# A change to a kernel

A Trainium2 kernel in Tile for eight cores. Each change is traced through the code before it is run; then its result is given, and at the end why.

## The inputs

From the reference program:

~~~python
kernel_name = 'mk_perceiver_d1_seqx_r2_fb670f'
~~~

The reference program's inputs, by name, type and shape, before any split over the cores:

~~~text
x: bfloat16 [8, 64, 512]
ctx_1024: bfloat16 [8, 1601, 512]
L0_xattn_Wq: bfloat16 [512, 512]
L0_xattn_bq: bfloat16 [512]
L0_xattn_Wk: bfloat16 [512, 512]
L0_xattn_bk: bfloat16 [512]
L0_xattn_Wv: bfloat16 [512, 512]
L0_xattn_bv: bfloat16 [512]
L0_attn_Wq: bfloat16 [512, 512]
L0_attn_Wk: bfloat16 [512, 512]
L0_attn_Wv: bfloat16 [512, 512]
L0_attn_gq: bfloat16 [32]
L0_attn_gk: bfloat16 [32]
L0_attn_Wo: bfloat16 [512, 512]
L0_attn_bo: bfloat16 [512]
L0_attn_ln_w: bfloat16 [512]
L0_attn_ln_b: bfloat16 [512]
L0_ffn_gate_w: bfloat16 [8, 512]
L0_ffn_w_gate: bfloat16 [8, 256, 512]
L0_ffn_w_up: bfloat16 [8, 256, 512]
L0_ffn_w_down: bfloat16 [8, 512, 256]
~~~

## The kernel

This version passes the check below.

~~~python
import numpy as np
import concourse.tile as tile
from concourse import mybir
BF = mybir.dt.bfloat16
F32 = mybir.dt.float32
ACT = mybir.ActivationFunctionType
ALU = mybir.AluOpType
AX = mybir.AxisListType
_ALL = ("core_a", "core_b", "hbm")
D = 512
T = 64
LN_EPS = 1e-5
SCALE = 1.0 / float(np.sqrt(512.0))
GROUPS = [list(range(8))]
W = (7, 0, 0, 0, 0, 0, 2, 0, 5)
LN_EXP = "natural_log_exp_and_others"
def input_shard_spec():
    return {
        "x": (_ALL, None, None),
        "ctx_1024": (_ALL, None, None),
        "L0_ffn_w_gate": (_ALL, None, None),
        "L0_ffn_w_up": (_ALL, None, None),
        "L0_ffn_w_down": (_ALL, None, None),
    }
def kernel(tc: tile.TileContext, ins: dict, outs: list) -> None:
    nc = tc.nc
    PE, DVE, SC, GP, SP = nc.tensor, nc.vector, nc.scalar, nc.gpsimd, nc.sync
    mm = PE.matmul
    x_d = ins["x"][0]
    ctx_d = ins["ctx_1024"][0]
    with (
        tc.sbuf_pool(name="w", bufs=1) as wp,
        tc.sbuf_pool(name="s", bufs=1) as sp,
    ):
        xgu = [wp.tile([128, 8, 2, D], BF, name="xgu%d" % u) for u in range(2)]
        xwd = [wp.tile([128, 8, n], BF, name="xwd%d" % i) for i, n in enumerate((D, 256, 256))]
        fin = sp.tile([128, 8, 256], BF, name="fin")
        EN = mybir.EngineType
        with (
            tc.collective(
                replica_groups=GROUPS, shared_outs=[xgu[0][:], xgu[1][:], xwd[0][:], xwd[1][:], xwd[2][:], fin[:]], sems=9, entry_for_body_only=False
            ) as cc,
            tc.manual_schedule(engines={EN.PE, EN.DVE, EN.Activation, EN.SP, EN.Pool}),
        ):
            SC.preload_act_table_set(LN_EXP)
            wz = wp.tile([128, 512], BF, name="wz")
            DVE.memset(wz[:], 0.0)
            identt = wp.tile([128, 128], BF, name="ident")
            ident = identt[:]
            GP.memset(ident, 0.0)
            GP.affine_select(
                out=ident, in_=ident, compare_op=ALU.not_equal, fill=1.0, base=0, pattern=[[-1, 128]], channel_multiplier=1
            )
            x_sb = wp.tile([T, D], BF, name="x_sb")
            def wload(key, name):
                t = wp.tile([128, 4, D], BF, name=name)
                SP.dma_start(out=t[:], in_=ins[key][:, :].rearrange("(c p) e -> p c e", p=128))
                return t
            wk_x = wload("L0_xattn_Wk", "wk_x")
            SP.dma_start(out=x_sb[:], in_=x_d)
            bq = wp.tile([1, D], BF, name="row_bq")
            SC.dma_start(out=bq[:], in_=ins["L0_xattn_bq"][:].unsqueeze(0))
            wq_x = wload("L0_xattn_Wq", "wq_x")
            ctxN = wp.tile([128, 12, D], BF, name="ctxN")
            ctx_v = ctx_d[0:1536, :].rearrange("(p j) d -> p j d", j=12)
            ctxL = wp.tile([34, 2, D], BF, name="ctxL")
            for g in range(2):
                SP.dma_start(out=ctxN[:, 4 * g : 4 * g + 4, :], in_=ctx_v[:, 4 * g : 4 * g + 4, :])
            SP.dma_start(out=ctxL[:, 0, :], in_=ctx_d[1536:1570, :])
            SP.dma_start(out=ctxL[:, 1, :], in_=ctx_d[1567:1601, :])
            SP.dma_start(out=ctxN[:, 8:12, :], in_=ctx_v[:, 8:12, :])
            wv_x = wload("L0_xattn_Wv", "wv_x")
            wg_n = wp.tile([128, 2, D], BF, name="wg_n")
            SP.dma_start(out=wg_n[:], in_=ins["L0_ffn_w_gate"][0].rearrange("(c p) h -> p c h", p=128))
            wu_n = wp.tile([128, 2, D], BF, name="wu_n")
            SP.dma_start(out=wu_n[:], in_=ins["L0_ffn_w_up"][0].rearrange("(c p) h -> p c h", p=128))
            wq_a = wload("L0_attn_Wq", "wq_a")
            wk_a = wload("L0_attn_Wk", "wk_a")
            wd_n = wp.tile([128, 4, 256], BF, name="wd_n")
            SP.dma_start(out=wd_n[:], in_=ins["L0_ffn_w_down"][0].rearrange("(c p) i -> p c i", p=128))
            gw_n = wp.tile([8, D], BF, name="gw_n")
            SP.dma_start(out=gw_n[:], in_=ins["L0_ffn_gate_w"][:, :])
            wv_a = wload("L0_attn_Wv", "wv_a")
            wo_a = wload("L0_attn_Wo", "wo_a")
            lnr = wp.tile([16, 128], BF, name="lnr")
            for n, key in enumerate(("L0_attn_ln_b", "L0_attn_ln_w", "L0_xattn_bv", "L0_attn_bo")):
                GP.dma_start(out=lnr[4 * n : 4 * n + 4, :], in_=ins[key][:].rearrange("(c p) -> c p", p=128))
            gqk = wp.tile([32, 2], BF, name="gqk")
            GP.dma_start(out=gqk[:, 0:1], in_=ins["L0_attn_gq"][:].unsqueeze(1))
            GP.dma_start(out=gqk[:, 1:2], in_=ins["L0_attn_gk"][:].unsqueeze(1))
            swapt = wp.tile([128, 128], BF, name="swap")
            swap = swapt[:]
            blkt = wp.tile([128, 128], BF, name="blk")
            blk = blkt[:]
            stackt = wp.tile([128, 64], BF, name="stack")
            stack = stackt[:]
            rankt = wp.tile([128, 8], F32, name="rankw")
            rankw = rankt[:]
            tgtt = wp.tile([128, 4], F32, name="tgt")
            tgt = tgtt[:]
            id64 = ident[0:T, 0:T]
            id8 = ident[0:8, 0:8]
            def const(shape, dt, val, name, eng=DVE):
                t = wp.tile(shape, dt, name=name)
                eng.memset(t[:], val)
                return t
            epsc = const([128, 1], F32, LN_EPS, "epsc")
            eps2 = const([128, 1], F32, LN_EPS * LN_EPS, "eps2")
            mrow = const([128, 8], F32, 0.0, "mrow")
            lb = const([128, 1], F32, 10.0 * float(np.log(2.0)), "lb")
            sbias = const([128, 1], F32, -15.0 * 0.29514, "sbias")
            mhalf = const([128, 1], F32, -0.5, "mhalf")
            ones1 = const([1, T], BF, 1.0, "ones1")
            onesM = const([128, 128], BF, 1.0 / 512.0, "onesM")
            neg1 = const([1, 34], BF, 0.0, "neg1", GP)
            GP.memset(neg1[:, 0:3], -60000.0)
            E = const([128, 4, 128], BF, 0.0, "E", GP)
            ET = wp.tile([128, 4, 128], BF, name="ET")
            gwT = wp.tile([128, 4, 8], BF, name="gwT")
            for j in range(8):
                DVE.memset(rankt[:, j : j + 1], 8.0 - j)
            for j in range(4):
                for h in range(2):
                    DVE.memset(tgtt[64 * h : 64 * h + 64, j : j + 1], 8.0 - 2.0 * j - h)
            DVE.memset(blkt[:], 0.0)
            for j in range(4):
                DVE.memset(blkt[32 * j : 32 * j + 32, 32 * j : 32 * j + 32], 1.0)
            DVE.tensor_tensor(stackt[:], ident[:, 0:64], ident[:, 64:128], op=ALU.add)
            for h in range(2):
                DVE.tensor_copy(swapt[:, 64 * h : 64 * h + 64], ident[:, 64 - 64 * h : 128 - 64 * h])
            lnb = wp.tile([128, 4], BF, name="lnb")
            wv_c = wp.tile([128, 4, D], BF, name="wv_c")
            wo_c = wp.tile([128, 4, D], BF, name="wo_c")
            scrap2 = [wp.tile([128, D], BF, name="scrap2%d" % i) for i in range(4)]
            scrap = wp.tile([128, D], BF, name="scrap")
            def row_mean(w, n, eng=None):
                p = w.shape[0]
                if eng is not None:
                    eng.tensor_scalar(
                        scrap2[n % 4][0:p, :], w, 1.0 / 512.0, 0.0, op0=ALU.mult, op1=ALU.add, accum_out=mrow[0:p, n : n + 1]
                    )
                    return
                SC.activation(scrap[0:p, :], w, ACT.Copy, scale=1.0 / 512.0, accum_out=mrow[0:p, n : n + 1])
            def centre(out, w, n, eng):
                p = w.shape[0]
                eng.tensor_scalar(out, w, mrow[0:p, n : n + 1], None, op0=ALU.subtract)
            def evac(out, in_, eng):
                if eng == "v":
                    return DVE.tensor_copy(out, in_)
                return SC.copy(out, in_)
            wgu = wp.tile([128, 4, D], BF, name="wgu")
            wd0 = wp.tile([128, D], BF, name="wd0")
            wd1 = wp.tile([128, 2, 256], BF, name="wd1")
            wd = [wd0[:], wd1[:, 0, :], wd1[:, 1, :]]
            with (
                tc.psum_pool(name="t1", bufs=3) as ptr,
                tc.psum_pool(name="a1", bufs=1) as pa,
                tc.psum_pool(name="b1", bufs=1) as pb,
            ):
                junk = pb.tile([128, D], F32, name="junk")
                def warm(n, cols=512):
                    for _ in range(n):
                        mm(junk[:, 0:cols], wz[:, 0:128], wz[:, 0:cols], start=True, stop=True)
                warm(W[0])
                wkT = wp.tile([128, 4, D], BF, name="wkT")
                wkp = []
                for ep in range(2):
                    ps = ptr.tile([128, 2, 4, 128], BF, name="tr")
                    wkp.append(ps)
                    for e2 in range(2):
                        for dc in range(4):
                            e = 2 * ep + e2
                            PE.transpose(ps[:, e2, dc, :], wk_x[:, dc, e * 128 : (e + 1) * 128], ident)
                st = sp.tile([T, 6], F32, name="ln0_st")
                mv0 = sp.tile([T, 2], F32, name="ln0_mv")
                DVE.bn_stats(out=st[:], in_=x_sb[:])
                DVE.bn_aggr(out=mv0[:], in_=st[:])
                r0 = sp.tile([T, 1], F32, name="r0")
                SC.activation(r0[:], mv0[:, 1:2], ACT.Ln, bias=epsc[0:T, :])
                SC.activation(r0[:], r0[:], ACT.Exp, scale=-0.5)
                x0c = sp.tile([T, D], BF, name="x0c")
                DVE.tensor_scalar(x0c[:], x_sb[:], mv0[:, 0:1], None, op0=ALU.subtract)
                xtp = pa.tile([128, 4, T], BF, name="a")
                for c in range(4):
                    PE.transpose(xtp[:, c, :], x0c[:, c * 128 : (c + 1) * 128], id64)
                xT = sp.tile([128, 4, T], BF, name="xT")
                xn = sp.tile([T, D], BF, name="xn")
                DVE.tensor_scalar(xn[:], x_sb[:], mv0[:, 0:1], r0[:], op0=ALU.subtract, op1=ALU.mult)
                evac(wkT[:, 0:2, :], wkp[0][:].rearrange("p a b c -> p a (b c)"), "s")
                evac(xT[:], xtp[:], "s")
                evac(wkT[:, 2:4, :], wkp[1][:].rearrange("p a b c -> p a (b c)"), "v")
                warm(W[1])
                ps = ptr.tile([128, 4, T], BF, name="tr")
                for c in range(4):
                    PE.transpose(ps[:, c, :], xn[:, c * 128 : (c + 1) * 128], id64)
                xnT = sp.tile([128, 4, T], BF, name="xnT")
                evac(xnT[:], ps[:], "v")
                NB = (512, 290)
                ctxT = [wp.tile([128, 4, 2, NB[g]], BF, name="ctxT%d" % g) for g in range(2)]
                m16 = sp.tile([128, 2], BF, name="m16")
                nm = sp.tile([128, 2], F32, name="nm")
                lsum = sp.tile([128, 2], F32, name="lsum")
                O = [sp.tile([128, D], BF, name="O%d" % g) for g in range(2)]
                swg = sp.tile([128, 2, T], BF, name="swg")
                wgt = sp.tile([128, 2], F32, name="wgt")
                P = [sp.tile([128, NB[g]], BF, name="P%d" % g) for g in range(2)]
                PT = [sp.tile([128, 4 - g, 128], BF, name="PT%d" % g) for g in range(2)]
                Ls = {}
                opss = {}
                def ctx_tr(g, jj, eng):
                    j0 = 8 * g + 2 * jj
                    ps = ptr.tile([128, 2, 4, 128], BF, name="tr")
                    for j in range(2):
                        for dc in range(4):
                            PE.transpose(ps[:, j, dc, :], ctxN[:, j0 + j, dc * 128 : (dc + 1) * 128], ident)
                    h, p0 = (jj // 2, (jj % 2) * 256) if g == 0 else (jj, 0)
                    dst = ctxT[g][:, :, h, p0 : p0 + 256].rearrange("p c (j s) -> p j c s", j=2)
                    evac(dst, ps[:], eng)
                qps = pa.tile([128, 4, T], F32, name="a")
                for m in range(4):
                    sl = slice(m * 128, (m + 1) * 128)
                    for k in range(4):
                        mm(qps[:, m, :], wq_x[:, k, sl], xnT[:, k, :], start=m == 0 and k == 0, stop=False)
                for m in range(4):
                    mm(qps[:, m, :], bq[:, m * 128 : (m + 1) * 128], ones1[:], start=False, stop=m == 3)
                qT = sp.tile([128, 4, T], BF, name="qT")
                evac(qT[:], qps[:], "v")
                ctx_tr(0, 0, "s")
                q2ps = pa.tile([128, 4, T], F32, name="a")
                warm(W[2], 256)
                for k in range(4):
                    for m in range(4):
                        sl = slice(m * 128, (m + 1) * 128)
                        mm(
                            q2ps[:, m, :], wkT[:, k, sl], qT[:, k, :], start=k == 0 and m == 0, stop=k == 3 and m == 3
                        )
                q2T = sp.tile([128, 4, T], BF, name="q2T")
                evac(q2T[:], q2ps[:], "v")
                def tail_tr(eng):
                    ps = ptr.tile([128, 2, 4, 34], BF, name="tr")
                    for h in range(2):
                        for dc in range(4):
                            PE.transpose(ps[:, h, dc, :], ctxL[:, h, dc * 128 : (dc + 1) * 128], ident[0:34, 0:34])
                    evac(ctxT[1][:, :, :, 256:290].rearrange("p c h s -> p h c s"), ps[:], eng)
                def logits(g):
                    n = NB[g]
                    L = pb.tile([128, D], F32, name="L%d" % g)
                    Ls[g] = L
                    for k in range(4):
                        for h in range(2):
                            tail = g == 1 and h == 1
                            mm(
                                L[64 * h : 64 * h + 64, 0:n],
                                q2T[:, k, :],
                                ctxT[g][:, k, h, :],
                                start=k == 0,
                                stop=k == 3 and not tail,
                            )
                            if tail and k == 3:
                                mm(L[64:128, 256:290], ones1[:], neg1[:], start=False, stop=True)
                def soft(g):
                    L = Ls[g][:, 0 : NB[g]]
                    DVE.tensor_reduce(m16[:, g : g + 1], L, axis=AX.X, op=ALU.max)
                    DVE.tensor_single_scalar(nm[:, g : g + 1], m16[:, g : g + 1], -SCALE, op=ALU.mult)
                    SC.activation(
                        P[g][:], L, ACT.Exp, bias=nm[:, g : g + 1], scale=SCALE, accum_out=lsum[:, g : g + 1]
                    )
                def ptrans(g):
                    nj, nf = 4 - g, NB[g] // 128
                    ps = pb.tile([128, nj, 128], BF, name="junk") if g else ptr.tile([128, nj, 128], BF, name="tr")
                    for j in range(nf):
                        PE.transpose(ps[:, j, :], P[g][:, j * 128 : (j + 1) * 128], ident)
                    if g == 1:
                        PE.transpose(ps[0:34, 2, :], P[1][:, 256:290], ident)
                        DVE.tensor_copy(PT[1][0:34, 2, :], ps[0:34, 2, :])
                    DVE.tensor_copy(PT[g][:, 0:nf, :], ps[:, 0:nf, :])
                def pv(g, halves):
                    nj, w = 4 - g, D // halves
                    opss[g] = [
                        pb.tile([128, w], F32, name="O0p" if g == 0 else "L%d" % u) for u in range(halves)
                    ]
                    for u in range(halves):
                        for j in range(nj):
                            for h in range(2):
                                cs = slice(u * w, (u + 1) * w)
                                if g == 0:
                                    lhs, rhs = PT[0][:, j, 64 * h : 64 * h + 64], ctxN[:, 4 * h + j, cs]
                                elif j < 2:
                                    lhs, rhs = PT[1][:, j, 64 * h : 64 * h + 64], ctxN[:, 8 + 2 * h + j, cs]
                                else:
                                    lhs, rhs = PT[1][0:34, 2, 64 * h : 64 * h + 64], ctxL[:, h, cs]
                                mm(
                                    opss[g][u][64 * h : 64 * h + 64, :], lhs, rhs, start=j == 0, stop=j == nj - 1
                                )
                ctx_tr(0, 1, "v")
                ctx_tr(0, 2, "s")
                tail_tr("v")
                ctx_tr(0, 3, "v")
                lps = pa.tile([128, 16], BF, name="a")
                PE.transpose(lps[:], lnr[:], ident[0:16, 0:16])
                lnc = wp.tile([128, 4], F32, name="lnc")
                DVE.tensor_copy(lnc[:], lps[:, 4:8])
                DVE.tensor_copy(lnb[:], lps[:, 0:4])
                bcb = wp.tile([128, 8], BF, name="bcb")
                DVE.tensor_copy(bcb[:], lps[:, 8:16])
                ctx_tr(1, 0, "v")
                ctx_tr(1, 1, "v")
                R4 = wp.tile([32, 4, 32], BF, name="R4")
                GP.tensor_copy(R4[:], ident[0:32, 0:32].unsqueeze(1).to_broadcast([32, 4, 32]))
                Jf = wp.tile([128, 128], F32, name="Jf")
                GP.tensor_tensor(Jf[:], ident, swap, op=ALU.add)
                logits(0)
                logits(1)
                def wgu_tr(n):
                    w = (wg_n, wu_n)[n]
                    ps = ptr.tile([128, 4, 2, 128], BF, name="tr")
                    for hc in range(4):
                        for ic in range(2):
                            PE.transpose(ps[:, hc, ic, :], w[:, ic, hc * 128 : (hc + 1) * 128], ident)
                    return lambda: evac(
                        wgu[:, :, n * 256 : (n + 1) * 256], ps[:].rearrange("p a b c -> p a (b c)"), "s"
                    )
                ev0 = wgu_tr(0)
                ev1 = wgu_tr(1)
                row_mean(wv_x[:, 0, :], 0)
                row_mean(wv_x[:, 1, :], 1)
                soft(0)
                soft(1)
                mx = sp.tile([128, 1], BF, name="mx")
                DVE.tensor_tensor(mx[:], m16[:, 0:1], m16[:, 1:2], op=ALU.max)
                oth = pa.tile([128, 16], F32, name="a")
                mm(oth[:, 2:4], R4[:].rearrange("p a b -> p (a b)"), gqk[:], start=True, stop=True)
                mm(oth[:, 8:16], onesM[:], bcb[:], start=True, stop=True)
                mm(oth[:, 0:1], swap, mx[:], start=True, stop=True)
                Mx = sp.tile([128, 1], F32, name="Mx")
                DVE.tensor_tensor(Mx[:], oth[:, 0:1], mx[:], op=ALU.max)
                nM = sp.tile([128, 1], F32, name="nM")
                DVE.tensor_single_scalar(nM[:], Mx[:], -SCALE, op=ALU.mult)
                ah = sp.tile([128, 2], F32, name="ah")
                SC.activation(ah[:], m16[:], ACT.Exp, bias=nM[:], scale=SCALE)
                gqk32 = wp.tile([128, 2], F32, name="gqk32")
                DVE.tensor_copy(gqk32[:], oth[:, 2:4])
                bm = wp.tile([128, 2], F32, name="bm")
                DVE.tensor_reduce(bm[:], oth[:, 8:16].rearrange("p (n c) -> p n c", n=2), axis=AX.X, op=ALU.add)
                bcol = wp.tile([128, 2, 4], F32, name="bcol")
                GP.tensor_tensor(
                    bcol[:],
                    bcb[:].rearrange("p (n c) -> p n c", n=2),
                    bm[:].unsqueeze(2).to_broadcast([128, 2, 4]),
                    op=ALU.subtract,
                )
                xTb = sp.tile([128, 4, T], BF, name="xTb")
                GP.tensor_tensor(xTb[:], xT[:], bcol[:, 0, :].unsqueeze(2).to_broadcast([128, 4, T]), op=ALU.add)
                GQ = wp.tile([128, 128], BF, name="GQ")
                GP.tensor_scalar(GQ[:], blk, gqk32[:, 0:1], None, op0=ALU.mult)
                mv0b = sp.tile([T, 1], BF, name="mv0b")
                GP.tensor_copy(mv0b[:], mv0[:, 0:1])
                bms = wp.tile([128, 1], F32, name="bms")
                GP.tensor_tensor(bms[:], bm[:, 0:1], bm[:, 1:2], op=ALU.add)
                mrb = wp.tile([128, 8], BF, name="mrb")
                GK = wp.tile([128, 4], BF, name="GK")
                GP.tensor_scalar(
                    GK[:], blk.rearrange("p (j d) -> p j d", j=4)[:, :, 0], gqk32[:, 1:2], None, op0=ALU.mult
                )
                ptrans(0)
                ptrans(1)
                al = sp.tile([128, 2], F32, name="al")
                DVE.tensor_tensor(al[:], ah[:], lsum[:], op=ALU.mult)
                ev0()
                ev1()
                pv(0, 1)
                lt = pa.tile([128, 2], F32, name="a")
                mm(lt[:], Jf[:], al[:], start=True, stop=True)
                row_mean(wv_x[:, 2, :], 2, DVE)
                row_mean(wv_x[:, 3, :], 3, DVE)
                GP.tensor_copy(mrb[:, 0:4], mrow[:, 0:4])
                pv(1, 2)
                SC.copy(O[0][:], opss[0][0][:])
                lr = sp.tile([128, 1], F32, name="lr")
                DVE.tensor_reduce(lr[:], lt[:], axis=AX.X, op=ALU.add)
                centre(wv_c[:, 0, :], wv_x[:, 0, :], 0, DVE)
                DVE.reciprocal(lr[:], lr[:])
                centre(wv_c[:, 1, :], wv_x[:, 1, :], 1, DVE)
                DVE.tensor_scalar(wgt[:], ah[:], lr[:], None, op0=ALU.mult)
                evac(O[1][:, 0:256], opss[1][0][:], "s")
                for g in range(2):
                    DVE.tensor_scalar(swg[:, g, :], stack, wgt[:, g : g + 1], None, op0=ALU.mult)
                evac(O[1][:, 256:512], opss[1][1][:], "s")
                centre(wv_c[:, 2, :], wv_x[:, 2, :], 2, DVE)
                centre(wv_c[:, 3, :], wv_x[:, 3, :], 3, DVE)
                x1p = []
                def x1_own(u):
                    t = pb.tile([128, 2, T], F32, name="O0p" if u == 0 else "L1")
                    x1p.append(t)
                    mm(t[:], ident, xTb[:, 2 * u : 2 * u + 2, :], start=True, stop=False)
                x1_own(0)
                bps = pb.tile([128, 8], F32, name="junk")
                for k in range(4):
                    for h in range(2):
                        for n in range(2):
                            for a in range(2):
                                i, c = 4 * h + 2 * n + a, 2 * a + h
                                mm(
                                    bps[:, i : i + 1],
                                    (wq_a, wk_a)[n][:, k, c * 128 : (c + 1) * 128],
                                    lnb[:, k : k + 1],
                                    start=k == 0 and i == 0,
                                    stop=k == 3 and i == 7,
                                )
                SC.copy(E[:].rearrange("p g (a c) -> p g a c", a=2)[:, :, :, 0], bps[:].rearrange("p (g a) -> p g a", a=2))
                oT = sp.tile([128, 4, T], BF, name="oT")
                for u in range(2):
                    otp = pa.tile([128, 2, T], F32, name="a") if u else ptr.tile([128, 2, T], F32, name="tr")
                    for c in range(2):
                        for g in range(2):
                            cc_ = 2 * u + c
                            mm(
                                otp[:, c, :],
                                O[g][:, cc_ * 128 : (cc_ + 1) * 128],
                                swg[:, g, :],
                                start=g == 0 and c == 0,
                                stop=g == 1 and c == 1,
                            )
                    evac(oT[:, 2 * u : 2 * u + 2, :], otp[:], "v")
                x1_own(1)
                etp = ptr.tile([128, 544], BF, name="tr")
                for c in range(4):
                    PE.transpose(etp[:, 512 + 8 * c : 520 + 8 * c], gw_n[:, c * 128 : (c + 1) * 128], id8)
                for g in range(4):
                    PE.transpose(etp[:, 128 * g : 128 * g + 128], E[:, g, :], ident)
                evac(ET[:].rearrange("p g c -> p (g c)"), etp[:, 0:512], "s")
                evac(gwT[:].rearrange("p a b -> p (a b)"), etp[:, 512:544], "s")
                for u, ks in ((0, (0, 1)), (1, (0, 1)), (0, (2, 3)), (1, (2, 3))):
                    for k in ks:
                        for m in range(2):
                            sl = slice((2 * u + m) * 128, (2 * u + m + 1) * 128)
                            mm(x1p[u][:, m, :], wv_c[:, k, sl], oT[:, k, :], start=False, stop=k == 3 and m == 1)
                xs = sp.tile([128, 4, T], BF, name="xs")
                x1sq = sp.tile([128, 4, T], BF, name="x1sq")
                xcb = sp.tile([128, 4, T], BF, name="xcb")
                for u in range(2):
                    hs = slice(2 * u, 2 * u + 2)
                    DVE.tensor_tensor(
                        xs[:, hs, :], x1p[u][:], lnc[:, hs].unsqueeze(2).to_broadcast([128, 2, T]), op=ALU.mult
                    )
                    SC.activation(x1sq[:, hs, :], x1p[u][:], ACT.Square)
                xco = sp.tile([128, 4, T], BF, name="xco")
                for u in range(2):
                    evac(xcb[:, 2 * u : 2 * u + 2, :], x1p[u][:], "v")
                for u in range(2):
                    hs = slice(2 * u, 2 * u + 2)
                    DVE.tensor_tensor(
                        xco[:, hs, :], x1p[u][:], bcol[:, 1, hs].unsqueeze(2).to_broadcast([128, 2, T]), op=ALU.add
                    )
            for u in range(2):
                inc_gu = cc.remote_dma_broadcast_einops(
                    xgu[u][:], wgu[:, 2 * u : 2 * u + 2, :], remote_sem=cc.sems[5 * u], repeat="R p k f -> S p R k f"
                )
                cc.wait_inc(cc.sems[5 * u], inc_gu, acquire=[xgu[u][:]])
            with (
                tc.psum_pool(name="t2", bufs=2) as ptr,
                tc.psum_pool(name="a2", bufs=2) as pa,
                tc.psum_pool(name="b2", bufs=1) as pb,
            ):
                def warm(n, dst):
                    for _ in range(n):
                        mm(dst, wz[:, 0:128], wz[:, 0 : dst.shape[1]], start=True, stop=True)
                epx = ptr.tile([128, T + 1], F32, name="tr")
                eps_ = epx[:, 0:T]
                qkp = [pa.tile([128, 2, 2, T], F32, name="a") for _ in range(2)]
                def qk_main(a, ns=(0, 1)):
                    for n in ns:
                        for h in range(2):
                            sl = slice((2 * a + h) * 128, (2 * a + h + 1) * 128)
                            for k in range(4):
                                first = h == 0 and n == 0 and k == 0
                                mm(
                                    qkp[a][:, h, n, :], (wq_a, wk_a)[n][:, k, sl], xs[:, k, :], start=first, stop=False
                                )
                qk_main(0, (0,))
                for k in range(4):
                    mm(eps_, onesM[:], x1sq[:, k, :], start=k == 0, stop=k == 3)
                qk_main(0, (1,))
                qk_main(1)
                lv = sp.tile([128, T], F32, name="lv")
                SC.activation(lv[:], eps_, ACT.Ln, scale=1.0 + LN_EPS, bias=eps2[:])
                sd = sp.tile([128, T], BF, name="sd")
                SC.activation(sd[:], lv[:], ACT.Exp, scale=0.5)
                vq = sp.tile([128, T], F32, name="vq")
                DVE.tensor_scalar(vq[:], eps_, 1.0 + LN_EPS, LN_EPS * LN_EPS, op0=ALU.mult, op1=ALU.add)
                for a in range(2):
                    for h in range(2):
                        for n in range(2):
                            mm(
                                qkp[a][:, h, n, :],
                                ET[64 * a : 64 * a + 64, 2 * h + n, :],
                                sd[64 * a : 64 * a + 64, :],
                                start=False,
                                stop=h == 1 and n == 1,
                            )
                for h in range(2):
                    hm = epx[64 * h : 64 * h + 64, T : T + 1]
                    mm(hm, id64, mv0b[:], start=True, stop=False)
                    for k in range(4):
                        mm(hm, oT[:, k, :], mrb[:, k : k + 1], start=False, stop=k == 3)
                for k in (2, 3):
                    row_mean(wo_a[:, k, :], 4 + k, DVE)
                    centre(wo_c[:, k, :], wo_a[:, k, :], 4 + k, GP)
                row_mean(wo_a[:, 0, :], 4, DVE)
                row_mean(wo_a[:, 1, :], 5, DVE)
                m1 = sp.tile([128, 1], F32, name="m1")
                DVE.tensor_tensor(m1[:], epx[:, T : T + 1], bms[:], op=ALU.add)
                centre(wo_c[:, 0, :], wo_a[:, 0, :], 4, GP)
                flat = [qkp[a][:].rearrange("p a b c -> p (a b c)") for a in range(2)]
                sqs = [sp.tile([128, 4 * T], BF, name="sq%d" % a) for a in range(2)]
                rv = sp.tile([128, T], F32, name="rv")
                for a in range(2):
                    SC.activation(sqs[a][:], flat[a], ACT.Square)
                SC.activation(rv[:], eps_, ACT.Ln, bias=epsc[:])
                SC.activation(rv[:], rv[:], ACT.Exp, scale=-0.5)
                rns = []
                qks = []
                for a in range(2):
                    ssp = ptr.tile([128, 4 * T], F32, name="tr")
                    warm(W[4 + a], ssp[:])
                    mm(ssp[:], blk, sqs[a][:], start=True, stop=True)
                    rn = sp.tile([128, 4 * T], F32, name="rn%d" % a)
                    rns.append(rn)
                    DVE.scalar_tensor_tensor(
                        rn[:].rearrange("p (a t) -> p a t", a=4),
                        vq[:].unsqueeze(1).to_broadcast([128, 4, T]),
                        1e-24,
                        ssp[:].rearrange("p (a t) -> p a t", a=4),
                        op0=ALU.mult,
                        op1=ALU.max,
                    )
                for a in range(2):
                    SC.activation(rns[a][:], rns[a][:], ACT.Ln, scale=float(2.0**20))
                for a in range(2):
                    SC.activation(rns[a][:], rns[a][:], ACT.Exp, scale=-0.5, bias=lb[:])
                xv = sp.tile([128, 4, T], BF, name="xv")
                DVE.tensor_tensor(xv[:], xcb[:], rv[:].unsqueeze(1).to_broadcast([128, 4, T]), op=ALU.mult)
                def norm(a):
                    qk = sp.tile([128, 2, 2, T], BF, name="qk%d" % a)
                    DVE.tensor_tensor(qk[:].rearrange("p a b c -> p (a b c)"), flat[a], rns[a][:], op=ALU.mult)
                    qks.append(qk)
                wdp = pb.tile([128, 2, 4, 128], BF, name="big")
                for hc in range(4):
                    for ic in range(2):
                        PE.transpose(wdp[:, ic, hc, :], wd_n[:, hc, ic * 128 : (ic + 1) * 128], ident)
                evac(wd0[:], wdp[:, 0].rearrange("p b c -> p (b c)"), "v")
                for q in range(2):
                    evac(
                        wd1[:, q].rearrange("p (c f) -> p c f", c=2),
                        wdp[:, 1].rearrange("p (c q) f -> p c q f", c=2)[:, :, q, :],
                        "v",
                    )
                big = pb.tile([128, 4, D], F32, name="big")
                norm(0)
                norm(1)
                for i, n in enumerate((1, 2, 8)):
                    inc_wd = cc.remote_dma_broadcast_einops(
                        xwd[i][:], wd[i], remote_sem=cc.sems[n], repeat="R p f -> S p R f"
                    )
                    cc.wait_inc(cc.sems[n], inc_wd, acquire=[xwd[i][:]])
                vpx = ptr.tile([128, 257], F32, name="tr")
                vps = vpx[:, 0:256]
                warm(W[6], vps)
                wv4 = wv_a[:].rearrange("p k (a b f) -> p k b a f", a=2, b=2)
                for k in range(4):
                    for h in range(2):
                        mm(
                            vps[64 * h : 64 * h + 64, :].rearrange("p (a f) -> p a f", a=2),
                            xv[:, k, :],
                            wv4[:, k, h],
                            start=k == 0,
                            stop=k == 3,
                        )
                gkq = ptr.tile([128, D], F32, name="tr")
                warm(W[7], gkq[:, 0:256])
                gq = sp.tile([128, 4, T], F32, name="gq")
                gk = sp.tile([128, 8], F32, name="gk")
                vg = sp.tile([128, 8, 32], BF, name="vg")
                rs = sp.tile([128, 2, 4, T], BF, name="rs")
                def align(a):
                    for h in range(2):
                        for j in range(4):
                            pr = slice(32 * j, 32 * j + 32)
                            mm(
                                big[64 * h : 64 * h + 64, j, a * T : (a + 1) * T],
                                qks[a][pr, h, 1, :],
                                qks[a][pr, h, 0, :],
                                start=True,
                                stop=True,
                                tile_position=(32 * j, 64 * h),
                            )
                def sig(a):
                    SC.activation(rs[:, a], big[:, :, a * T : (a + 1) * T], ACT.Sigmoid, bias=sbias[:], scale=15.0)
                def gates(a):
                    for h in range(2):
                        mm(
                            gkq[64 * h : 64 * h + 64, 256 + 4 * a : 260 + 4 * a],
                            qks[a][:, h, 1, :],
                            GK[:],
                            start=True,
                            stop=True,
                        )
                    mm(
                        gkq[:, 128 * a : 128 * a + 128].rearrange("p (h t) -> p h t", h=2),
                        GQ[:],
                        qks[a][:, :, 0, :],
                        start=True,
                        stop=True,
                    )
                    js = slice(4 * a, 4 * a + 4)
                    DVE.tensor_copy(gk[:, js], gkq[:, 256 + 4 * a : 260 + 4 * a])
                    DVE.tensor_tensor(
                        vg[:, js, :],
                        vps[:, 128 * a : 128 * a + 128].rearrange("p (j d) -> p j d", d=32),
                        gk[:, js].unsqueeze(2).to_broadcast([128, 4, 32]),
                        op=ALU.mult,
                    )
                colT = sp.tile([128, 4, T], BF, name="colT")
                SC.preload_act_table(ACT.Sigmoid)
                align(0)
                GP.tensor_copy(mrb[:, 4:8], mrow[:, 4:8])
                gates(0)
                centre(wo_c[:, 1, :], wo_a[:, 1, :], 5, DVE)
                align(1)
                gates(1)
                DVE.tensor_copy(gq[:], gkq[:, 0:256].rearrange("p (h t) -> p h t", h=4))
                sig(0)
                sig(1)
                SC.preload_act_table(ACT.Silu)
                cpw = [pa.tile([128, 256], F32, name="a") for _ in range(2)]
                cps = [t[:, 0:128].rearrange("p (a t) -> p a t", a=2) for t in cpw]
                warm(W[8], cpw[0][:])
                x2p = []
                def x2_own():
                    for u in range(2):
                        t = ptr.tile([128, 2, T], F32, name="tr")
                        x2p.append(t)
                        mm(t[:], ident, xco[:, 2 * u : 2 * u + 2, :], start=True, stop=False)
                for a in range(2):
                    if a:
                        x2_own()
                    for h in range(2):
                        for j in range(4):
                            mm(
                                cps[h][32 * j : 32 * j + 32, a, :],
                                vg[64 * h : 64 * h + 64, 4 * a + j, :],
                                rs[64 * h : 64 * h + 64, a, j, :],
                                start=True,
                                stop=True,
                                tile_position=(64 * h, 32 * j),
                            )
                        DVE.tensor_tensor(colT[:, 2 * a + h, :], cps[h][:, a, :], gq[:, 2 * a + h, :], op=ALU.mult)
                for k in range(4):
                    for u in range(2):
                        for m in range(2):
                            sl = slice((2 * u + m) * 128, (2 * u + m + 1) * 128)
                            mm(x2p[u][:, m, :], wo_c[:, k, sl], colT[:, k, :], start=False, stop=k == 3 and m == 1)
                xc2 = sp.tile([128, 4, T], BF, name="xc2")
                for h in range(2):
                    for k in range(4):
                        mm(
                            cpw[0][64 * h : 64 * h + 64, 128:129],
                            colT[:, k, :],
                            mrb[:, 4 + k : 5 + k],
                            start=k == 0,
                            stop=k == 3,
                        )
                evac(xc2[:, 0:2, :], x2p[0][:], "v")
                evac(xc2[:, 2:4, :], x2p[1][:], "s")
                x2sq = sp.tile([128, 4, T], BF, name="x2sq")
                for u in range(2):
                    SC.activation(x2sq[:, 2 * u : 2 * u + 2, :], x2p[u][:], ACT.Square)
                mt = sp.tile([128, 1], F32, name="mt")
                DVE.tensor_tensor(mt[:], cpw[0][:, 128:129], m1[:], op=ALU.add)
            with (
                tc.psum_pool(name="t3", bufs=2) as ptr,
                tc.psum_pool(name="a3", bufs=2) as pa,
                tc.psum_pool(name="b3", bufs=1) as pb,
            ):
                gu = [pb.tile([128, D], F32, name="gu%d" % p) for p in range(3)]
                scp = pb.tile([128, 16], F32, name="gu3")
                fps = [pa.tile([128, D], F32, name="a") for _ in range(2)]
                fp = [fps[c][64 * c : 64 * c + 64, 0:256] for c in range(2)]
                for h in range(2):
                    for k in range(4):
                        mm(scp[64 * h : 64 * h + 64, 8:16], xc2[:, k, :], gwT[:, k, :], start=k == 0, stop=False)
                def gate_up(p, ks=range(4)):
                    for k in ks:
                        for h in range(2):
                            mm(
                                gu[p][64 * h : 64 * h + 64, :],
                                xc2[:, k, :],
                                xgu[k // 2][:, 2 * p + h, k % 2, :],
                                start=k == 0,
                                stop=k == 3,
                            )
                gate_up(0, (0, 1))
                for h in range(2):
                    for k in range(4):
                        mm(
                            scp[64 * h : 64 * h + 64, 0:1], x2sq[:, k, :], onesM[:, 0:1], start=False, stop=k == 3
                        )
                for p in range(1, 3):
                    gate_up(p, (0, 1))
                v2 = sp.tile([128, 1], F32, name="v2")
                DVE.tensor_scalar(v2[:], scp[:, 0:1], 4.0, 4.0 * LN_EPS, op0=ALU.mult, op1=ALU.add)
                r2h = sp.tile([128, 1], F32, name="r2h")
                GP.tensor_tensor(r2h[:], v2[:], mhalf[:], op=ALU.pow)
                top = sp.tile([128, 1], F32, name="top")
                DVE.tensor_reduce(top[:], scp[:, 8:16], axis=AX.X, op=ALU.max)
                eq = sp.tile([128, 8], F32, name="eq")
                DVE.scalar_tensor_tensor(eq[:], scp[:, 8:16], top[:], rankw, op0=ALU.is_ge, op1=ALU.mult)
                fst = sp.tile([128, 1], F32, name="fst")
                DVE.tensor_reduce(fst[:], eq[:], axis=AX.X, op=ALU.max)
                mr = sp.tile([128, 4], F32, name="mr")
                DVE.tensor_scalar(mr[:], tgt, fst[:], r2h[:], op0=ALU.is_equal, op1=ALU.mult)
                th = sp.tile([128, 1], F32, name="th")
                SC.activation(th[:], top[:], ACT.Tanh, scale=r2h[:])
                rm = sp.tile([128, 4], F32, name="rm")
                DVE.scalar_tensor_tensor(rm[:], mr[:], th[:], mr[:], op0=ALU.mult, op1=ALU.add)
                hTs = []
                hhs = []
                sls = []
                def silu(p):
                    sl_ = sp.tile([128, 256], F32, name="sl%d" % p)
                    SC.activation(sl_[:], gu[p][:, 0:256], ACT.Silu, scale=rm[:, p : p + 1])
                    sls.append(sl_)
                def act(p):
                    hhs.append(sp.tile([128, 256], BF, name="hh%d" % p))
                    DVE.scalar_tensor_tensor(
                        hhs[p][:], gu[p][:, 256:512], rm[:, p : p + 1], sls[p][:], op0=ALU.mult, op1=ALU.mult
                    )
                def turn(p, eng="v"):
                    ps = ptr.tile([128, 2, 128], BF, name="tr")
                    hTs.append(sp.tile([128, 2, 128], BF, name="hT%d" % p))
                    for ic in range(2):
                        PE.transpose(ps[:, ic, :], hhs[p][:, ic * 128 : (ic + 1) * 128], ident)
                    evac(hTs[p][:], ps[:], eng)
                def wdown(p):
                    for e in range(2):
                        for c in range(2):
                            mm(
                                fp[c],
                                hTs[p][:, 0, 64 * e : 64 * e + 64],
                                xwd[0][:, 2 * p + e, 256 * c : 256 * c + 256],
                                start=False,
                                stop=False,
                            )
                def wdown1(p, q):
                    for e in range(2):
                        for c in range(2):
                            mm(
                                fp[c][:, 128 * q : 128 * q + 128],
                                hTs[p][:, 1, 64 * e : 64 * e + 64],
                                xwd[1 + q][:, 2 * p + e, 128 * c : 128 * c + 128],
                                start=False,
                                stop=p == 3 and e == 1 and q == 1,
                            )
                for p in range(3):
                    gate_up(p, (2, 3))
                silu(0)
                silu(1)
                act(0)
                act(1)
                gu.append(pb.tile([128, D], F32, name="gu3"))
                gate_up(3, (0, 1))
                silu(2)
                act(2)
                turn(0, "s")
                turn(1)
                gate_up(3, (2, 3))
                silu(3)
                for m in range(2):
                    for c in range(2):
                        mm(fp[c][:, 128 * m : 128 * m + 128], xc2[:, 2 * c + m, :], ident, start=m == 0, stop=False)
                turn(2)
                act(3)
                wdown(0)
                wdown(1)
                wdown1(0, 0)
                wdown(2)
                turn(3)
                wdown1(1, 0)
                wdown1(2, 0)
                wdown(3)
                wdown1(3, 0)
                for p in range(4):
                    wdown1(p, 1)
                ob = sp.tile([128, 256], BF, name="ob")
                pieces = ((0, 32, SP, 3), (32, 64, SC, 4), (64, 96, SP, 6), (96, 128, SC, 7))
                DVE.tensor_scalar(ob[0:64, :], fp[0], mt[0:64, :], None, op0=ALU.add)
                SC.activation(ob[64:128, :], fp[1], ACT.Identity, bias=mt[64:128, :])
                for lo, hi, _, n in pieces:
                    inc_f = cc.remote_dma_broadcast_einops(
                        fin[lo:hi, :, :], ob[lo:hi, :], remote_sem=cc.sems[n], repeat="R p f -> S p R f"
                    )
                    cc.wait_inc(cc.sems[n], inc_f, acquire=[fin[lo:hi, :, :]])
        for lo, hi, eng, _ in pieces:
            c, t = lo // 64, lo % 64
            eng.dma_start(
                out=outs[0][:, t : t + hi - lo, 256 * c : 256 * c + 256].rearrange("b t f -> t b f"),
                in_=fin[lo:hi, :, :],
            )
~~~

## The check

Each version is built for the chip and then run in the instruction-level simulator with its race detector on. The run must end, and the outputs must be finite and agree with the reference within bounds. A version can fail by a data race, a semaphore race, a deadlock, NaN or inf, wrong values, a read of memory that it has not written, or a refusal by the build. The simulator fills memory that was never written with NaN and refuses most reads of bytes that still belong to an earlier tile. Tile gives a tile its slot at its first write; tiles of one tag take their slots in the order in which the code first writes them, while other ready work may be reordered; a deadlock over slots is found when the kernel is built. The race detector takes semaphore waits and drains, with what follows from them, as order. Queue order serves between TensorE's matmuls and transposes, except in the row-tile case below; on another engine it does not order a compute instruction's write after an earlier compute instruction's read, whatever the distance. It also counts as data races, when nothing orders them, two engines on one PSUM bank and 32-partition quadrant, reads included; two matmuls from different row tiles of one tiling mode into one bank and quadrant; and two Pool instructions in which different Q7 cores both read or both write the same 16 partitions, the cores being counted from each operand's start partition. A wait on an engine's compute instruction covers its earlier compute instructions. Most reads of SBUF or PSUM bytes last written under another tensor's name are refused, padding included.

## Change 1, to the kernel above

~~~diff
--- before.py
+++ after.py
@@ -12,7 +12,7 @@
 LN_EPS = 1e-5
 SCALE = 1.0 / float(np.sqrt(512.0))
 GROUPS = [list(range(8))]
-W = (7, 0, 0, 0, 0, 0, 2, 0, 5)
+W = (7, 0, 0, 0, 0, 0, 4, 0, 5)
 LN_EXP = "natural_log_exp_and_others"
 def input_shard_spec():
     return {
@@ -465,8 +465,8 @@
                 def warm(n, dst):
                     for _ in range(n):
                         mm(dst, wz[:, 0:128], wz[:, 0 : dst.shape[1]], start=True, stop=True)
-                epx = ptr.tile([128, T + 1], F32, name="tr")
-                eps_ = epx[:, 0:T]
+                epx = ptr.tile([128, T], F32, name="tr")
+                eps_ = epx[:]
                 qkp = [pa.tile([128, 2, 2, T], F32, name="a") for _ in range(2)]
                 def qk_main(a, ns=(0, 1)):
                     for n in ns:
@@ -498,25 +498,18 @@
                                 start=False,
                                 stop=h == 1 and n == 1,
                             )
-                for h in range(2):
-                    hm = epx[64 * h : 64 * h + 64, T : T + 1]
-                    mm(hm, id64, mv0b[:], start=True, stop=False)
-                    for k in range(4):
-                        mm(hm, oT[:, k, :], mrb[:, k : k + 1], start=False, stop=k == 3)
                 for k in (2, 3):
                     row_mean(wo_a[:, k, :], 4 + k, DVE)
                     centre(wo_c[:, k, :], wo_a[:, k, :], 4 + k, GP)
                 row_mean(wo_a[:, 0, :], 4, DVE)
                 row_mean(wo_a[:, 1, :], 5, DVE)
-                m1 = sp.tile([128, 1], F32, name="m1")
-                DVE.tensor_tensor(m1[:], epx[:, T : T + 1], bms[:], op=ALU.add)
                 centre(wo_c[:, 0, :], wo_a[:, 0, :], 4, GP)
                 flat = [qkp[a][:].rearrange("p a b c -> p (a b c)") for a in range(2)]
                 sqs = [sp.tile([128, 4 * T], BF, name="sq%d" % a) for a in range(2)]
                 rv = sp.tile([128, T], F32, name="rv")
+                SC.activation(rv[:], eps_, ACT.Ln, bias=epsc[:])
                 for a in range(2):
                     SC.activation(sqs[a][:], flat[a], ACT.Square)
-                SC.activation(rv[:], eps_, ACT.Ln, bias=epsc[:])
                 SC.activation(rv[:], rv[:], ACT.Exp, scale=-0.5)
                 rns = []
                 qks = []
@@ -634,6 +627,11 @@
                 SC.preload_act_table(ACT.Silu)
                 cpw = [pa.tile([128, 256], F32, name="a") for _ in range(2)]
                 cps = [t[:, 0:128].rearrange("p (a t) -> p a t", a=2) for t in cpw]
+                for h in range(2):
+                    hm = cpw[1][64 * h : 64 * h + 64, 128:129]
+                    mm(hm, id64, mv0b[:], start=True, stop=False)
+                    for k in range(4):
+                        mm(hm, oT[:, k, :], mrb[:, k : k + 1], start=False, stop=k == 3)
                 warm(W[8], cpw[0][:])
                 x2p = []
                 def x2_own():
@@ -676,7 +674,8 @@
                 for u in range(2):
                     SC.activation(x2sq[:, 2 * u : 2 * u + 2, :], x2p[u][:], ACT.Square)
                 mt = sp.tile([128, 1], F32, name="mt")
-                DVE.tensor_tensor(mt[:], cpw[0][:, 128:129], m1[:], op=ALU.add)
+                DVE.tensor_tensor(mt[:], cpw[0][:, 128:129], bms[:], op=ALU.add)
+                DVE.tensor_tensor(mt[:], cpw[1][:, 128:129], mt[:], op=ALU.add)
             with (
                 tc.psum_pool(name="t3", bufs=2) as ptr,
                 tc.psum_pool(name="a3", bufs=2) as pa,
~~~

### Trace

**Step 1. Hunks in order.**
- `W[6]` goes from 2 to 4. This means two more zero matmuls into `vps` (pool t2, tag "tr").
- `epx` shrinks from `[128, T + 1]` to `[128, T]`, and `eps_` becomes the whole tile. It stays one bank under tag "tr".
- The ten `hm` matmuls into `epx` column 64 are removed, and so is the DVE add that made `m1`. The `Ln` into `rv` moves ahead of the two `Square` activations.
- The ten `hm` matmuls return after `cpw` is created and now target `cpw[1][..., 128:129]` (pool a2, tag "a").
- `mt` is now made by two DVE adds: `cpw[0]` column 128 plus `bms`, then `cpw[1]` column 128 plus `mt`.

**Step 2. The longer warm-up.** `warm(W[6], vps)` issues four matmuls of `wz[:, 0:128]` by `wz[:, 0:256]` with `start=True, stop=True`. The real products follow with `start=k == 0` for each half `h`, so each half clears its own quadrants and overwrites the zeros. Two extra zero writes leave the values alone, and `wz` was set by `DVE.memset(wz[:], 0.0)`. This closes at once.

**Step 3. Leftover uses of removed names.** Does anything still read `epx[:, T : T + 1]` or `m1`? The only reader of `m1` was the `mt` add, which now reads `bms`. The column `T` slice appeared only in the removed lines. No out-of-range slice or undefined name remains.

**Step 4. `epx`, its readers and the slot chain.** Tag "tr" in t2 has two slots, and its first writes run epx, ssp(0), ssp(1), vpx, gkq, x2p[0], x2p[1]. ssp(1) takes the slot of `epx`, so it needs the last reader of `epx` to finish. The readers are `lv` (ACT), `vq` (DVE) and `rv` (ACT). The `rv` read now stands before `sqs[0]` on ACT and depends only on `eps_` and `epsc`. ssp(1) waits for `sqs[1]`, a later ACT instruction, in any case. No cycle forms.

With the `hm` matmuls gone, could the DVE `vq` read and the ACT `rv` read meet in one bank? The Trainium skill's PSUM page says that two engines colliding on a bank and quadrant, reads included, is an error. Tile serializes any same-bank pair of two engines within one tensor. Both reads go through the one tile `epx`, so they are ordered, just as `lv` and `vq` are.

**Step 5. ACT order and values.** `rv` goes Ln, Square, Square, Exp. The Ln result is held in `rv` until `SC.activation(rv[:], rv[:], ACT.Exp, scale=-0.5)`. The squares write `sqs` and read `flat`, so they do not touch `rv`. `xv` reads `rv` later. The value is unchanged.

**Step 6. The slots of `cpw`.** Before the change, `cpw[0]` was first written by `warm(W[8], cpw[0][:])` and `cpw[1]` by the h=1 products. Now `hm` writes `cpw[1]` first and the warm-up writes `cpw[0]` second. The first write therefore takes a slot of `qkp`, freed once `norm(0)` or `norm(1)` has read `flat[a]`. Both norms stand well before this point in DVE order and need only `rns` and `flat`. The swap of banks has no other consequence, because every later access goes through the list entry. The forecast here is no deadlock.

**Step 7. Operands of the moved matmuls.** `id64` and `mv0b` are both bf16 with 64 rows. `mv0b` was written by `GP.tensor_copy(mv0b[:], mv0[:, 0:1])` and never again. `oT` is a single named tile, written in the first phase. Columns 0..3 of `mrb` come from `GP.tensor_copy(mrb[:, 0:4], mrow[:, 0:4])`. The later Pool copy fills only columns 4..7, so k=0, 1 and 3 still read the `wv` means. All these tiles live in outer SBUF pools.

**Step 8. Accumulation bits.** For h=0 the `id64` matmul has `start=True` on partitions 0..63, which is quadrants 0 and 1. The matmuls k=0..3 then add, and the group ends at k=3. For h=1 the same happens on quadrants 2 and 3, so h=1 does not clear the bits of h=0. All 128 partitions of column 128 get written.

Can the later products destroy that column? `cps[1]` is `cpw[1][:, 0:128]`, and its matmuls write columns 0..63 for a=0 and 64..127 for a=1, each with `start=True`. On the PSUM page `first_mm` clears bits over the bank and quadrants but not data. Column 128 has no further accumulating write after its group ends, so its data survive. The warm-up's 256 columns go to `cpw[0]` only, which is what keeps the sum from being zeroed.

**Step 9. Row tiles.** This is the delicate place. The `id64` matmul has K=64 from partition 0, so it uses rows 0..63. The later h=1 products into the same bank use `tile_position=(64 * h, 32 * j)`, which is rows 64..127. Do two row tiles of one mode write one bank and quadrant unordered? Their tiles differ in width, 64 columns against 32. Also, each `id64` matmul is followed by four `oT` matmuls with K=128, which occupy all row groups. Five full-array warm-ups and the h=0 products then come before the first h=1 product. A full-row matmul cannot overlap either partial-row one, and matmuls start and complete in program order. The pair is separated.

Within `hm` itself, the `id64` matmul and the K=128 matmuls are of different modes and run in queue order. For h=1 the column half differs as well. No bank conflict is found here.

**Step 10. DVE against PE on `cpw[1]`.** DVE reads `cps[1][:, a, :]` and, at the end, column 128. The PE writes are `hm`, then a=0, then a=1. All of them belong to one tile, so Tile orders each cross-engine pair. The extra final read also holds the bank until `mt` is finished. The a3 pool's tiles must wait for it, but in DVE order it precedes `v2` and everything else that uses t3/a3/b3, so no wait turns back on itself.

**Step 11. The two `mt` adds.** Each has one PSUM input and one SBUF input, which stays within the one-PSUM-input limit, and both are fp32 `[128,1]`. The second reads `mt` and writes it in place, element for element. A same-engine read after write is unsafe without a semaphore according to the VectorE page, but Tile tracks the RAW on `mt` and emits the wait. `bms` was written on Pool long before. The sum is `cpw[0] + bms + hm`, the same terms as before with a different fp32 association.

**Step 12. Weighing.** No fault was found. The riskiest new access is the `hm` column sharing bank `cpw[1]` with products from rows 64..127. It is closed by the difference in width of the two tiles, 64 columns against 32, so that they are not of one mode, and by the bits-only effect of `start=True`. The forecast is a pass. What doubt remains lies in how the detector treats that row-tile pair.

Verdict before the run: it passes the check (chance of passing: 87 in 100).

### Result

The version passed the check.

## Why change 1 passed

A near version was refused by the build:

~~~text
ValueError: I-887: both tensor inputs of this Vector instruction are in PSUM, and the engine takes the second as zeros. Copy one of them to SBUF first
I-887 was traced at kernel.py:736
~~~

From that version to this one:

~~~diff
--- before.py
+++ after.py
@@ -675,7 +675,6 @@
                     SC.activation(x2sq[:, 2 * u : 2 * u + 2, :], x2p[u][:], ACT.Square)
                 mt = sp.tile([128, 1], F32, name="mt")
-                DVE.scalar_tensor_tensor(
-                    mt[:], cpw[0][:, 128:129], bms[:], cpw[1][:, 128:129], op0=ALU.add, op1=ALU.add
-                )
+                DVE.tensor_tensor(mt[:], cpw[0][:, 128:129], bms[:], op=ALU.add)
+                DVE.tensor_tensor(mt[:], cpw[1][:, 128:129], mt[:], op=ALU.add)
             with (
                 tc.psum_pool(name="t3", bufs=2) as ptr,
~~~

The place most easily broken is the final sum. The mean correction now sits in column 128 of `cpw[1]`, while the `wo_a` row-mean part sits in column 128 of `cpw[0]`, so two PSUM columns must be added with `bms`. The near version did that in one `scalar_tensor_tensor` with `cpw[0][:, 128:129]` and `cpw[1][:, 128:129]` as its two tensor inputs, and the build refused it: both tensor inputs of a Vector instruction in PSUM, the second taken as zeros. The PSUM page states the same rule.

Here `DVE.tensor_tensor(mt[:], cpw[0][:, 128:129], bms[:], op=ALU.add)` pairs one PSUM column with SBUF, and `DVE.tensor_tensor(mt[:], cpw[1][:, 128:129], mt[:], op=ALU.add)` pairs the other with the SBUF partial sum. Tile orders the second add after the first through `mt`.

The column itself survives because the later products in `cpw[1]` write only columns 0 to 127, and their `start=True` clears bits over the bank, not data. The K=64 `id64` matmuls on rows 0 to 63 and the products on rows 64 to 127 are not of one tiling mode: their tiles differ in width, 64 columns against 32.

On a chip. No chip run of this version is shown, and a pass in the simulator leaves that open.

The trace in hindsight. The forecast was right. Step 11 decided it: one PSUM and one SBUF input per add. Step 7 leaves out k=2 in "k=0, 1 and 3 still read the `wv` means": the loop runs over all four k, and column 2 of `mrb` is a `wv` mean as well. Step 9 has the queue order right in "Five full-array warm-ups and the h=0 products then come before the first h=1 product", but neither the warm-ups nor the h=0 products write `cpw[1]`; within that bank what keeps the pair out of the row-tile rule is that its tiles differ in width, 64 columns against 32. Step 9 goes beyond the pages in "A full-row matmul cannot overlap either partial-row one": the pages give only that matmuls start and complete in program order. Step 6's slot claim omits `sqs`, whose `Square` also reads `flat[a]`; it too precedes. The pass settles the row-tile doubt for the detector only.

To carry over. When a change splits a sum over two PSUM tiles, check each Vector add that joins them for more than one PSUM tensor input, and check that later `start=True` writes in the bank leave the stored column alone.
